# A change to a kernel

A Trainium2 kernel in raw Bass. Each change is traced through the code before it is run; then its result is given, and at the end why.

## The inputs

The reference program's inputs, by name, type and shape:

~~~text
x: float32 [12500, 32]
src: int32 [200000]
dst: int32 [200000]
edge_attr_10: float32 [200000, 10]
edge_attr_3: float32 [200000, 3]
edge_weight: float32 [200000]
L0_gnn_W1: float32 [10, 16]
L0_gnn_W2: float32 [16, 896]
L1_gnn_attn_w: float32 [64]
~~~

## The kernel

This version passes the check below. Parts that the changes do not touch are left out, as marked.

~~~python
import concourse.bass as bass
from concourse import mybir
from contextlib import ExitStack
def gnn_resnorm_kernel(nc, x, src, dst, emb, vec, weight, W1, W2, attn, out):
    f32 = mybir.dt.float32
    f32r = mybir.dt.float32r
    i32 = mybir.dt.int32
    ALU = mybir.AluOpType
    ACT = mybir.ActivationFunctionType
    AX = mybir.AxisListType
    N, DIM = x.shape
    E = src.shape[0]
    NEMB, HID = W1.shape
    P = 125
    PG = 128
    PS = 112
    EP = E // P
    NP = N // P
    assert P * EP == E and P * NP == N
    C = 40
    PAIRS = EP // (2 * C)
    GT = 4
    GW = GT * P
    GC = C // GT
    G2 = 2 * GC
    PW = 2 * GT
    PC = C // PW
    RING = 2 * PC
# ... lines 29 to 32 left out
    KF = 32
    SD = 48
    EW = 2 * SD
# ... lines 36 to 40 left out
    ZW = E * DIM // (PG * NZ)
    assert ZW * PG * NZ == E * DIM and ZW == E // 64
    NSB = E // SB
    ZROW = E + 200
    PAD = 256
    R1 = DIM + 2
# ... lines 47 to 49 left out
    PW_S, PW_V, INV3 = 0.17677669529663687, 0.25, 0.5773502691896258
    KS = PW_S / HID ** 0.5
# ... lines 52 to 66 stand in the diff
    MAGIC = 1.5 * 2.0 ** 23
    FAR = 2.0 ** 100
    def edges(ap, width):
        return ap.rearrange("(p c) f -> p c f", c=EP) if width > 1 else ap.rearrange("(p c) -> p c", c=EP)
# ... lines 71 to 78 stand in the diff
            return ctx.enter_context(nc.sbuf_tensor(name, shape, dt))
        def sem(name):
            return ctx.enter_context(nc.semaphore(name))
        def dram(name, shape, dt=f32):
            return nc.dram_tensor(name, shape, dt, kind="Internal").ap()
        dstf_d = dram("dstf_d", (NSB, SB))
        end_d = dram("end_d", (N + 1, 1))
        xd_d = dram("xd_d", (E, DIM))
        sd_d = dram("sd_d", (E, 1))
        dir_d = dram("dir_d", (E, 3))
        keep_d = dram("keep_d", (E,))
        y0_d = dram("y0_d", (E + PAD, DIM))
        y1_d = dram("y1_d", (E + PAD, R1))
# ... lines 92 to 98 stand in the diff
        red = sb("red", [128, 3 * 32])
        attn_b = sb("attn_b", [P, 2 * DIM])
# ... lines 101 to 104 left out
        first_i = sb("first_i", [PG, NP], i32)
        last_i = sb("last_i", [PG, NP], i32)
# ... lines 107 to 115 left out
        iot = sb("iot", [128, NG4])
        G_ps = [ctx.enter_context(nc.psum_tensor(f"G_ps{i}", [128, 1024], f32)) for i in range(2)]
        T_ps = [ctx.enter_context(nc.psum_tensor(f"T_ps{i}", [128, 512], f32)) for i in range(2)]
        R_ps = ctx.enter_context(nc.psum_tensor("R_ps", [128, 512], f32))
        Y_ps = ctx.enter_context(nc.psum_tensor("Y_ps", [128, 512], f32))
        src_i = sb("src_i", [PG, EP], i32)
        idx = sb("idx", [PG, RING * PW], i32)
        edge = sb("edge", [PG, RING * PW * EW])
        edge_c = edge[:, :].rearrange("p (c f) -> p c f", f=EW)
        all_sems = {}
        def S(name):
            if name not in all_sems:
                all_sems[name] = sem(name)
            return all_sems[name]
        with ExitStack() as st:
            def sbt(name, shape, dt=f32):
                return st.enter_context(nc.sbuf_tensor(name, shape, dt))
# ... lines 133 to 143 left out
            NF = 8
# ... lines 145 to 154 left out
            zeros = sbt("zeros", [PG, ZW])
            w2x = sbt("w2x", [HID, NR * MO * NQ * KF])
            xp = sbt("xp", [PG, NP * DIM])
# ... lines 158 to 162 left out
            partf = sbt("partf", [P, 1])
            endh = sbt("endh", [P, 1])
# ... lines 165 to 171 stand in the diff
            ssel, psel, ksel = [sq[:, a * NSEL:(a + 1) * NSEL] for a in range(3)]
            selT = [blkbuf[0:SELB, a * 4 * P:(a + 1) * 4 * P] for a in range(2)]
            with nc.Block() as block:
                @block.sync
                def _(sp):
                    by_rows(sp, dst_i[:, :], edges(dst, 1), S("a_dst"))
                    sp.wait_ge(S("a_idxz"), 2)
                    by_rows(sp, src_i[0:P, :], edges(src, 1), S("a_src"))
                    sp.dma_start(prev_i[1:P, :], dst.rearrange("(p c) -> p c", c=EP)[0:P - 1, EP - 1:EP], allow_slow_non_contiguous=True).then_inc(S("a_prev"), 16)
                    sp.wait_ge(S("a_zero"), 1)
                    sp.wait_ge(S("a_tab"), 32)
                    for i in range(NZ):
                        sp.dma_start(xd_d.rearrange("e f -> (e f)").rearrange("(p w) -> p w", p=PG)[:, i * ZW:(i + 1) * ZW], zeros[:, :]).then_inc(S("a_xd0"), 16)
                    sp.dma_start(end_d[0:1, :], zeros[0:1, 0:1]).then_inc(S("a_end"), 16)
                    sp.dma_start(w2s[:, :], W2).then_inc(S("a_w"), 16)
                    sp.dma_start(attn_b[:, :], attn.rearrange("(a f) -> a f", a=1).broadcast_to([P, 2 * DIM])).then_inc(S("a_w"), 16)
                    sp.wait_ge(S("a_wh0"), 1)
                    for row, k0, k1 in ((2 * KF + 8, 0, 8), (2 * KF + 24, 8, NEMB)):
                        sp.dma_start(w1x[row:row + k1 - k0, :].rearrange("k (w j) -> k w j", j=HID),
                                     W1[k0:k1, :].rearrange("k (w j) -> k w j", w=1).broadcast_to([k1 - k0, MO, HID])).then_inc(S("a_w1"), 16)
                    by_rows(sp, dirv[:, :], vec.rearrange("(p c) f -> p (c f)", c=EP), S("a_vec"))
                    sp.dma_start(sd_d.rearrange("e a -> (e a)").rearrange("(p w) -> p w", p=64), zeros[0:64, 0:E // 64]).then_inc(S("a_pad"), 16)
                    sp.dma_start(y0_d[E:E + PAD, :].rearrange("(a b) f -> a (b f)", a=64), zeros[0:64, 0:4 * DIM]).then_inc(S("a_pad"), 16)
                    sp.dma_start(y1_d[E:E + PAD, :].rearrange("(a b) f -> a (b f)", a=64), zeros[0:64, 0:4 * R1]).then_inc(S("a_pad"), 16)
# ... lines 196 to 209 left out
                def _(pool):
# ... lines 211 to 239 left out
                    nc.gpsimd.indirect_dma_start(out=hx_keep[:, :], out_offset=None, in_=xp_d,
                                                 in_offset=bass.IndirectOffsetOnAxis(head_i[:, :], 0)).then_inc(S("a_hx"), 16)
                    pool.wait_ge(S("a_src"), 32)
                    def early(i):
                        for c in range(i * PW, (i + 1) * PW):
                            nc.gpsimd.indirect_dma_start(out=edge_c[:, c, 8:8 + DIM], out_offset=None, in_=xp_d,
                                                         in_offset=bass.IndirectOffsetOnAxis(src_i[:, c:c + 1], 0)).then_inc(S(f"b_gx{i}"), 16)
# ... lines 247 to 274 left out
                def _(dve):
                    n = [0]
                    def step(ins):
                        n[0] += 1
                        ins.then_inc(S("a_dve"), 1)
                        dve.wait_ge(S("a_dve"), n[0])
# ... lines 281 to 359 left out
                    V.tensor_tensor(dirv[:, :].rearrange("p (c a) -> p c a", a=3), dirv[:, :].rearrange("p (c a) -> p c a", a=3),
                                    rn[:, :].rearrange("p (c a) -> p c a", a=1).broadcast_to([P, EP, 3]), ALU.mult).then_inc(S("a_dir"), 1)
# ... lines 362 to 368 left out
                    step(V.tensor_scalar(t1[:, 0:1], partf[:, :], float(EP), float(EP), ALU.mult, ALU.add))
                    step(V.tensor_tensor(t1[:, 1:2], endh[:, :], t1[:, 0:1], ALU.is_le))
                    step(V.tensor_scalar(t1[:, 2:3], partf[:, :], float(E + 1), None, ALU.add))
# ... lines 372 to 374 left out
                    dve.wait_ge(S("a_iota"), 3)
                    step(V.tensor_copy(iot[:, :], iot_i[:, :]))
# ... lines 377 to 385 stand in the diff
                    dve.wait_ge(S("a_sel"), 1)
                    V.scalar_tensor_tensor(ksel[:, :], psel[:, :], -float(KL), ssel[:, :], ALU.mult, ALU.add).then_inc(S("a_sel"), 1)
                @block.scalar
                def _(act):
                    by_rows(act, xn[:, :], x.rearrange("(p k) f -> p (k f)", k=NP), S("a_x"))
                    act.wait_ge(S("a_dstf"), 1)
                    act.sem_inc(S("go"), 1)
                    by_rows(act, dstf_d.rearrange("a b -> (a b)").rearrange("(p c) -> p c", c=EP), dstf[:, 1:], S("a_dstd"))
                    act.wait_ge(S("a_xp"), 2)
                    act.sem_inc(S("go"), 1)
# ... lines 396 to 409 left out
                def _(pe):
# ... lines 411 to 413 left out
                    for a in range(2):
                        last = nc.tensor.matmul(G_ps[0][0:P, a * 512:a * 512 + NSB // 2], ones[0:P, 0:P], blkbuf[0:P, a * NSB // 2:(a + 1) * NSB // 2], start=True, stop=True)
# ... lines 416 to 419 left out
                    for o in range(NR * MO):
                        last = nc.tensor.transpose(G_ps[0][:, o * HID:(o + 1) * HID], w2x[:, o * 128:(o + 1) * 128], ident[0:HID, 0:HID])
# ... lines 422 to 425 left out
                    for a in range(2):
                        for b in range(4):
                            last = nc.tensor.transpose(T_ps[a][0:SELB, b * P:(b + 1) * P], (psel, ksel)[a][:, b * SELB:(b + 1) * SELB], ident[0:P, 0:P])
                        last.then_inc(S("a_selp"), 1)
        with ExitStack() as st:
            def sbt(name, shape, dt=f32):
                return st.enter_context(nc.sbuf_tensor(name, shape, dt))
# ... lines 433 to 435 left out
            HW = NQ * KF
            xv = two("xv", C * DIM)
            xt = sbt("xt", [P, DIM * C1])
            ds = two("ds", DIM * C1)
            em = two("em", C * NEMB)
            dr = two("dr", C * 3)
            kp = two("kp", 8 * C1)
# ... lines 443 to 446 left out
            HL = [sbt(f"HL{h}", [P, PW * HW]) for h in range(2)]
# ... lines 448 to 453 left out
            Z = two("Z", C1 * DIM)
            zr = sbt("zr", [P, C * DIM])
# ... lines 456 to 478 left out
            with nc.Block() as block:
# ... lines 480 to 483 left out
                        sp.sem_inc(S("go"), 1)
                    def load(ch, h):
                        if later(ch):
                            hold(S("b_al"), ch * PC - PC)
                            hold(S("b_em"), ch * 2 - 2)
                            hold(S("b_sp"), ch * NPC - NPC)
                            hold(S("b_fs"), ch * NPC - NPC)
                        by_rows(sp, xv[h][:, :], xd_d.rearrange("(p c) f -> p (c f)", c=EP)[:, bass.ds(ch * C * DIM, C * DIM)], S(f"b_ld{h}"))
                        by_rows(sp, em[h][:, :], emb.rearrange("(p c) f -> p (c f)", c=EP)[:, bass.ds(ch * C * NEMB, C * NEMB)], S(f"b_ld{h}"))
                        by_rows(sp, dr[h][:, :], dir_d.rearrange("(p c) f -> p (c f)", c=EP)[:, bass.ds(ch * C * 3, C * 3)], S(f"b_ld{h}"))
                        by_rows(sp, kp[h][:, :].rearrange("p (a c) -> p a c", c=C1)[:, :, 1:],
                                edges(keep_d, 1)[:, bass.ds(ch * C, C)].rearrange("p (a c) -> p a c", a=1).broadcast_to([P, 8, C]), S(f"b_ld{h}"))
# ... lines 496 to 502 left out
                    def store(ch):
                        hold(S("b_zr"), ch * NPC + NPC)
                        by_rows(sp, y0_d[0:E, :].rearrange("(p c) f -> p (c f)", c=EP)[:, bass.ds(ch * C * DIM, C * DIM)], zr[:, :], S("b_st"))
                    def turn(t, first=False, last=False):
                        for h in range(2):
                            ch = t * 2 + h
                            if not last:
                                load(ch + 2, h)
                            if not (first and h == 0) and not (last and h == 1):
                                load_post(ch + 1, 1 - h, t + h)
                            if not (first and h == 0):
                                store(ch - 1)
# ... lines 515 to 527 left out
                        pool.sem_inc(S("go"), 1)
# ... lines 529 to 531 left out
                    def turn(t):
                        fixed = isinstance(t, int)
                        for s in range(RING):
                            p = t * RING + s
                            for c in range(PW):
                                pace(p, c)
                                i = s * PW + c
                                if c == 0 and not fixed:
                                    nc.gpsimd.tensor_copy(idx[:, i:i + PW], src_i[:, bass.ds((p + RING) * PW, PW)]).then_inc(S("b_ix"), 1)
                                    hold(S("b_ix"), p - RING + 1)
                                col = src_i[:, (p + RING) * PW + c:(p + RING) * PW + c + 1] if fixed else idx[:, i:i + 1]
                                nc.gpsimd.indirect_dma_start(out=edge_c[:, i, 8:8 + DIM], out_offset=None, in_=xp_d,
                                                             in_offset=bass.IndirectOffsetOnAxis(col, 0)).then_inc(S(f"b_gx{s}"), 16)
# ... lines 545 to 694 left out
                        pe.sem_inc(S("go"), 1)
# ... lines 696 to 698 left out
                    def turn(t, first=False, last=False):
                        for g in range(G2):
                            n, k = t * G2 + g, g % 2
                            g2, p2 = (g + 2) % G2, t * RING + (g + 2) // 2
                            m, b = t * RING + g // 2 - 1, (g // 2 - 1) % 2
                            sums_due = not (first and g < 2)
                            round1(n, k)
                            if k == 0 and not (first and g < 4):
                                back(m - 1)
                            if not (last and g >= G2 - 2):
                                transposes(n + 2, g2, p2)
                            round2(n, k)
                            if not (last and g == G2 - 1):
                                hidden(n + 1, 1 - k)
                            if sums_due:
                                for u in ((0, 1), (2,))[k]:
                                    sum_round(m, b, u)
# ... lines 716 to 727 left out
                def _(dve):
# ... lines 729 to 795 left out
                    def sums(i, ch, h):
                        if i == 0:
                            dve.wait_ge(S("b_cs"), ch + 1)
                            dve.wait_ge(S("b_o"), ch * PC + PC)
                            if later(ch):
                                dve.wait_ge(S("b_zr"), ch * NPC - NPC)
                        part = slice(i * 8 * C1, (i + 1) * 8 * C1)
                        V.tensor_tensor_scan(out=Z[h][:, part], data0=kpp[h][:, :], data1=O[h][:, part],
                                             initial=0.0, op0=ALU.mult, op1=ALU.add).then_inc(S(f"b_z{h}"), 1)
                    def turn(t, first=False, last=False):
                        for g in range(G2):
# ... lines 807 to 824 left out
                            if k == 1:
                                q = (g + 5) // 2
                                more = not (last and q >= RING)
# ... lines 828 to 861 left out
                    dve.wait_ge(S("b_z1"), PAIRS * NPC)
                    V.tensor_copy(hx_keep[:, :], cols(Z[1])[:, C, :]).then_inc(S("tail"), 1)
                    dve.wait_ge(S("tail"), 1)
        NPIECE = 4
        KP = NP // NPIECE
# ... lines 867 to 869 left out
        def layer_norm(dve, step, i, v, out_v, sq_t, st, base):
            V = nc.vector
            vv, oo, sq = piece_of(v, i, DIM), piece_of(out_v, i, DIM), piece_of(sq_t, i, DIM)
            mean, var, rs = [st[:, j * NP + i * KP:j * NP + (i + 1) * KP] for j in range(3)]
            bc = lambda a: a.rearrange("p (k f) -> p k f", f=1).broadcast_to([P, KP, DIM])
# ... lines 875 to 881 left out
            step(V.reciprocal(rs, rs))
# ... lines 883 to 888 stand in the diff
            fixr = sbt("fixr", [P, DIM])
            ng = sbt("ng", [PG, NP * DIM])
# ... lines 891 to 901 stand in the diff
                return tbl[:, i * GS:(i + 1) * GS].rearrange("p (k f) -> p f k", k=KL)
            with nc.Block() as block:
# ... lines 904 to 907 left out
                def _(pool):
                    nc.gpsimd.indirect_dma_start(out=fixr[:, :], out_offset=None, in_=y0_d,
                                                 in_offset=bass.IndirectOffsetOnAxis(fix_i[:, :], 0)).then_inc(S("fixr"), 16)
                    pool.wait_ge(S("fix"), 1)
                    nc.gpsimd.indirect_dma_start(out=y0_d, out_offset=bass.IndirectOffsetOnAxis(fix_i[:, :], 0),
                                                 in_=fixr[:, :], in_offset=None).then_inc(S("fixr"), 16)
                    pool.wait_ge(S("fixr"), 32)
# ... lines 915 to 930 stand in the diff
                    n = [0]
                    def step(ins):
                        n[0] += 1
# ... lines 934 to 939 stand in the diff
                                    -1.0, FAR, ALU.add, ALU.mult).then_inc(S("c_far"), 1)
# ... lines 941 to 946 left out
                    for i in range(NPIECE):
                        dve.wait_ge(S(f"ng{i}"), 16 * KP)
# ... lines 949 to 951 left out
                        bc = lambda a: a.rearrange("p (k f) -> p k f", k=1).broadcast_to([P, KP, DIM])
                        V.tensor_copy(x1v[:, :, 0:DIM], x1)
                        step(V.tensor_tensor(sq, x1, bc(attn_b[:, DIM:2 * DIM]), ALU.mult))
                        V.tensor_reduce(sd[0:P, i * KP:(i + 1) * KP], sq, AX.X, ALU.add).then_inc(S("c_sd"), 1)
                        dve.wait_ge(S("c_sd"), i + 1)
                        step(V.tensor_tensor(sq, x1, bc(attn_b[:, 0:DIM]), ALU.mult))
                        V.tensor_reduce(x1v[:, :, DIM:DIM + 1], sq, AX.X, ALU.add).then_inc(S("c_x1e"), 1)
                    for i in range(NG4):
# ... lines 960 to 965 stand in the diff
                    act.wait_ge(S("c_far"), 2)
                    act.wait_ge(S("c_tbl"), 16 * NG4 + 16)
                    for i in range(NG4):
# ... lines 969 to 974 stand in the diff
                    by_rows(sp, sdt_d.rearrange("(p k) a -> p (k a)", k=NP), sd[0:P, :], S("c_sdt"))
                    sp.wait_ge(S("c_x1e"), NPIECE)
                    by_rows(sp, tab_d[0:N, :].rearrange("(p k) f -> p (k f)", k=NP), x1e[:, :], S("c_tab"))
                    sp.wait_ge(S("c_tab"), 48)
                    sp.wait_ge(S("c_far"), 2)
                    for i in range(NG4):
                        lo = R3 if i == NG4 - 1 else 0
                        hi = 127 if i == NG4 - 1 else 128
                        sp.dma_start(tbl[lo:hi, i * GS:(i + 1) * GS],
                                     tab_d.rearrange("(r k) f -> r (k f)", k=KL)[i * 128:i * 128 + hi - lo, :]).then_inc(S("c_tbl"), 16)
                    sp.dma_start(tbl[127:128, (NG4 - 1) * GS:], tab_d.rearrange("(r k) f -> r (k f)", k=KL)[HI - 1:HI, :]).then_inc(S("c_tbl"), 16)
                    sp.wait_ge(S("c_sdt"), 32)
        with ExitStack() as st:
            def sbt(name, shape, dt=f32):
                return st.enter_context(nc.sbuf_tensor(name, shape, dt))
            def two(name, w, dt=f32):
                return [sbt(f"{name}_{h}", [P, w], dt) for h in range(2)]
# ... lines 992 to 1006 stand in the diff
            sdf = two("sdf", C)
# ... lines 1008 to 1012 left out
            FS = T1 // 3
            dec = sbt("dec", [P, FS * C1])
# ... lines 1015 to 1077 stand in the diff
                        act.wait_ge(S("d_exp"), t * 4 + h * 2 + 1)
                        act.sem_inc(S("go"), 1)
                        for c in range(C):
# ... lines 1081 to 1133 stand in the diff
                            ins.then_inc(S("d_dve"), 1)
                            dve.wait_ge(S("d_dve"), t * 2 * STEPS + h * STEPS + n[0])
                        g = gx[h][0:P, :].rearrange("p (c f) -> p c f", f=T1)
                        dve.wait_ge(S(f"d_ld{h}"), t * 64 + 64)
                        V.tensor_scalar(rst[:, :], kp[h][:, :], -1.0, BIG, ALU.add, ALU.mult)
# ... lines 1139 to 1146 stand in the diff
                                                  initial=mx[1 - h][:, C:C + 1], op0=ALU.add, op1=ALU.max))
                        V.tensor_tensor(ex[:, 0:C], ee[:, :], mx[h][:, 1:C + 1], ALU.subtract)
                        step(V.tensor_tensor(ex[:, C:2 * C], mx[h][:, 0:C], mx[h][:, 1:C + 1], ALU.subtract))
                        V.memset(one[:, :], 0.0).then_inc(S("d_pre"), 1)
                        V.tensor_copy(wxv[:, 0, :], Zv[1 - h][:, C, :])
                        dve.wait_ge(S("d_exp"), t * 4 + h * 2 + 2)
                        rows = lambda a: a.rearrange("p (f c) -> p f c", f=1).broadcast_to([P, FS, C])
# ... lines 1154 to 1160 stand in the diff
                        dve.sem_inc(S("go"), 1)
                        for i in range(3):
                            part = slice(i * FS * C1, (i + 1) * FS * C1)
                            last = V.tensor_tensor_scan(out=Z[h][:, part], data0=dec[:, :], data1=wx[:, part], initial=0.0, op0=ALU.mult, op1=ALU.add)
                        last.then_inc(S(f"d_z{h}"), 1)
                        dve.wait_ge(S(f"d_z{h}"), t + 1)
                    one = sbt("one_d", [P, 1])
                    V.tensor_copy(sdf[1][:, C - 1:C], hsd[:, :]).then_inc(S("d_init"), 1)
                    V.memset(mx[1][:, C:C + 1], -BIG).then_inc(S("d_init"), 1)
# ... lines 1170 to 1196 stand in the diff
        both.close()
        with ExitStack() as st:
            def sbt(name, shape, dt=f32):
                return st.enter_context(nc.sbuf_tensor(name, shape, dt))
            fixr = sbt("fixr1", [P, R1])
# ... lines 1202 to 1205 left out
            ng = sbt("ng1", [PG, NP * R1])
# ... lines 1207 to 1209 left out
            with nc.Block() as block:
                @block.tensor
                def _(pe):
                    pe.wait_ge(S("e_dm"), 1)
                    nc.tensor.matmul(R_ps[0:P, 0:P], ones[0:P, 0:P], dm[:, :], start=True, stop=True).then_inc(S("e_mrow"), 1)
                    pe.wait_ge(S("e_dm"), 2)
                    nc.tensor.matmul(Y_ps[0:P, 0:P], ones[0:P, 0:P], dm[:, :], start=True, stop=True).then_inc(S("e_mrow"), 1)
# ... lines 1217 to 1219 left out
                def _(pool):
                    nc.gpsimd.indirect_dma_start(out=fixr[:, :], out_offset=None, in_=y1_d,
                                                 in_offset=bass.IndirectOffsetOnAxis(fix_i[:, :], 0)).then_inc(S("fixr"), 16)
                    pool.wait_ge(S("fix"), 2)
                    nc.gpsimd.indirect_dma_start(out=y1_d, out_offset=bass.IndirectOffsetOnAxis(fix_i[:, :], 0),
                                                 in_=fixr[:, :], in_offset=None).then_inc(S("fixr"), 16)
                    pool.wait_ge(S("fixr"), 64)
                    for k in range(NP):
                        nc.gpsimd.indirect_dma_start(out=ng[:, k * R1:(k + 1) * R1], out_offset=None, in_=y1_d,
                                                     in_offset=bass.IndirectOffsetOnAxis(last_i[:, k:k + 1], 0)).then_inc(S(f"ng{k // KP}"), 16)
# ... lines 1230 to 1232 left out
                    def step(ins):
                        n[0] += 1
                        ins.then_inc(S("e_dve"), 1)
                        dve.wait_ge(S("e_dve"), n[0])
# ... lines 1237 to 1297 left out
~~~

## The check

Each version is built for the chip and then run in the instruction-level simulator with its race detector on. The run must end, and the outputs must be finite and agree with the reference within bounds. A version can fail by a data race, a semaphore race, a deadlock, NaN or inf, wrong values, a read of memory that it has not written, or a refusal by the build. The simulator fills memory that was never written with NaN and refuses most reads of bytes that still belong to an earlier tile.

## Change 1, to the kernel above

~~~diff
--- before.py
+++ after.py
@@ -52,15 +52,19 @@
     KV = PW_V / HID ** 0.5
     C121 = 1.5 ** 0.5
     XCS = (11, 12)
-    XCP = sum(XCS)
+    NB = len(XCS)
+    XCB = sum(XCS)
+    ITERS = 2 * PAIRS // NB
     CGS = tuple(C - w for w in XCS)
+    EXB = (12, 11, 6)
+    E0 = sum(EXB)
+    assert ITERS * NB == 2 * PAIRS and NB % 2 == 0 and E0 == CGS[0] and len(EXB) % 2 == 1
     NG4 = 4
     KL = 26
     HI = -(-N // KL)
     R3 = 31
     assert 128 * (NG4 - 1) + 128 - R3 >= HI and R3 >= KL
-    XPS = tuple(w * P for w in XCS)
-    XPM = max(XPS)
+    XPM = max(XCS + EXB) * P
     FU = 17
     GS = KL * (DIM + 1)
     PE2 = P + 1
@@ -71,8 +75,12 @@
     def by_rows(eng, out_rows, in_rows, done):
         for r in (slice(0, PS), slice(PS, P)):
             eng.dma_start(out_rows[r], in_rows[r]).then_inc(done, 16)
-    def cols_before(ch, h, t):
-        return t * XCP + (XCS[0] if h else 0)
+    def cols_before(u, pos):
+        return E0 + u * XCB + sum(XCS[:pos])
+    def after(u, pos, d):
+        return u + (pos + d) // NB, (pos + d) % NB
+    def pair_of(u, pos):
+        return u * (NB // 2) + pos // 2
     ctx = ExitStack()
     with ctx:
         def sb(name, shape, dt=f32):
@@ -92,7 +100,8 @@
         tab_d = dram("tab_d", (HI * KL, DIM + 1))
         xp_d = dram("xp_d", (N, DIM))
         sdt_d = dram("sdt_d", (N, 1))
-        sel_d = dram("sel_d", (2, PAIRS * XCP, P))
+        NSEL = -(-(E0 + ITERS * XCB) // 4) * 4
+        sel_d = dram("sel_d", (2, NSEL, P))
         ident = sb("ident", [128, 128])
         ones = sb("ones", [128, 128])
         wst = sb("wst", [128, NR * 128])
@@ -165,7 +174,6 @@
             idx1 = sbt("idx1", [P, 1], i32)
             t1 = sbt("t1", [P, 4])
             tn = sbt("tn", [P, 4 * NP])
-            NSEL = PAIRS * XCP
             SELB = NSEL // 4
             iot_i = sbt("iot_i", [128, NG4], i32)
             iot_s = sbt("iot_s", [128, 1])
@@ -377,9 +385,11 @@
                     step(V.tensor_scalar(iot_s[:, :], iot[:, 0:1], float(R3), float(128 * (NG4 - 1) - R3), ALU.is_ge, ALU.mult))
                     step(V.tensor_tensor(iot[:, NG4 - 1:NG4], iot[:, 0:1], iot_s[:, :], ALU.add))
                     dve.wait_ge(S("a_src"), 32)
-                    for h in range(2):
-                        step(V.tensor_copy(ssel[:, :].rearrange("p (t c) -> p t c", c=XCP)[:, :, h * XCS[0]:h * XCS[0] + XCS[h]],
-                                           src_i[0:P, :].rearrange("p (t h c) -> p t h c", h=2, c=C)[:, :, h, CGS[h]:C]))
+                    step(V.memset(ssel[:, E0 + ITERS * XCB - 1:NSEL], 0.0))
+                    step(V.tensor_copy(ssel[:, 0:E0], src_i[0:P, 0:E0]))
+                    for pos in range(NB):
+                        step(V.tensor_copy(ssel[:, E0:E0 + ITERS * XCB].rearrange("p (u c) -> p u c", c=XCB)[:, :, sum(XCS[:pos]):sum(XCS[:pos + 1])],
+                                           src_i[0:P, :].rearrange("p (u h c) -> p u h c", h=NB, c=C)[:, :, pos, CGS[pos]:C]))
                     step(V.tensor_scalar(psel[:, :], ssel[:, :], 1.0 / KL, -(KL - 1) / (2.0 * KL), ALU.mult, ALU.add))
                     step(V.tensor_scalar(psel[:, :], psel[:, :], MAGIC, None, ALU.add))
                     V.tensor_scalar(psel[:, :], psel[:, :], -MAGIC, None, ALU.add).then_inc(S("a_sel"), 1)
@@ -883,6 +893,37 @@
             step(V.tensor_tensor(oo, vv, bc(rs), ALU.mult))
         both = ExitStack()
         tb = [both.enter_context(nc.sbuf_tensor(f"tb{l}", [128, NG4 * GS], f32r)) for l in range(2)]
+        hot = [both.enter_context(nc.sbuf_tensor(f"hot_{h}", [128, NG4 * XPM + 2], f32r)) for h in range(2)]
+        ab = [both.enter_context(nc.sbuf_tensor(f"ab_{g}", [128, XPM], f32)) for g in range(2)]
+        niot = both.enter_context(nc.sbuf_tensor("niot", [128, NG4], f32))
+        sd = both.enter_context(nc.sbuf_tensor("sd", [PG, NP], f32))
+        nodes = [edge[:, h * XPM:(h + 1) * XPM] for h in range(2)]
+        nodek = [edge[:, (2 + h) * XPM:(3 + h) * XPM] for h in range(2)]
+        NEX = len(EXB)
+        def load_nodes(sp, batch, q, width, b):
+            hi, k = [sel_d[a].rearrange("i p -> (i p)")[bass.ds(q * P, width * P)].rearrange("(a f) -> a f", a=1) for a in range(2)]
+            sp.dma_start(nodes[b][:, 0:width * P], hi.broadcast_to([128, width * P])).then_inc(S(f"d_nd{b}"), 16)
+            for a, r0, r1 in ((hi, R3, 127), (hi, 127, 128), (k, 0, 16), (k, 16, R3)):
+                sp.dma_start(nodek[b][r0:r1, 0:width * P], a.broadcast_to([r1 - r0, width * P])).then_inc(S(f"d_nd{b}"), 16)
+        def one_hot(act, batch, loaded, free_at, width, b):
+            w = width * P
+            act.wait_ge(S(f"d_nd{b}"), loaded * 80)
+            act.sem_inc(S("go"), 1)
+            if not isinstance(free_at, int) or free_at > 0:
+                act.wait_ge(S("d_col"), free_at)
+                act.sem_inc(S("go"), 1)
+            def distance(g):
+                if g >= 2 or not isinstance(batch, int) or batch > 0:
+                    act.wait_ge(S("d_hot"), batch * NG4 + g - 1)
+                nc.scalar.activation(ab[g % 2][:, 0:w], nodek[b][:, 0:w] if g == NG4 - 1 else nodes[b][:, 0:w], ACT.Abs, bias=niot[:, g:g + 1]).then_inc(S("d_ab"), 1)
+            def equal(g):
+                act.wait_ge(S("d_ab"), batch * NG4 + g + 1)
+                nc.scalar.activation(hot[b][:, g * XPM:g * XPM + w], ab[g % 2][:, 0:w], ACT.Relu, bias=ones[:, 0:1], scale=-1.0).then_inc(S("d_hot"), 1)
+            distance(0)
+            for g in range(NG4):
+                if g + 1 < NG4:
+                    distance(g + 1)
+                equal(g)
         with ExitStack() as st:
             def sbt(name, shape, dt=f32):
                 return st.enter_context(nc.sbuf_tensor(name, shape, dt))
@@ -891,11 +932,17 @@
             sqb = sbt("sqb", [P, NP * DIM])
             stt = sbt("stt", [P, 3 * NP])
             x1e = sbt("x1e", [P, NP * (DIM + 1)])
-            sd = sbt("sd", [PG, NP])
             tbl = sbt("tbl", [128, NG4 * GS])
             PADR = HI * KL - N
             ZPW = PADR * (DIM + 1) // (PG - P)
             assert ZPW * (PG - P) == PADR * (DIM + 1) and ZPW <= NP
+            def scatter_sd(pool, k0, k1):
+                for k in range(k0, k1):
+                    if k % KP == 0:
+                        pool.wait_ge(S("c_sd"), k // KP + 1)
+                    nc.gpsimd.indirect_dma_start(out=sd_d, out_offset=bass.IndirectOffsetOnAxis(first_i[:, k:k + 1], 0),
+                                                 in_=sd[:, k:k + 1], in_offset=None,
+                                                 bounds_check=E - 1, oob_is_err=False).then_inc(S("c_sdw"), 16)
             def by_feature(ap, i):
                 return ap[:, i * GS:(i + 1) * GS].rearrange("p (f k) -> p f k", k=KL)
             def by_node(i):
@@ -915,16 +962,10 @@
                     for k in range(NP):
                         nc.gpsimd.indirect_dma_start(out=ng[:, k * DIM:(k + 1) * DIM], out_offset=None, in_=y0_d,
                                                      in_offset=bass.IndirectOffsetOnAxis(last_i[:, k:k + 1], 0)).then_inc(S(f"ng{k // KP}"), 16)
-                    for k in range(NP):
-                        if k % KP == 0:
-                            pool.wait_ge(S("c_sd"), k // KP + 1)
-                        nc.gpsimd.indirect_dma_start(out=sd_d, out_offset=bass.IndirectOffsetOnAxis(first_i[:, k:k + 1], 0),
-                                                     in_=sd[:, k:k + 1], in_offset=None,
-                                                     bounds_check=E - 1, oob_is_err=False).then_inc(S("c_sdw"), 16)
+                    scatter_sd(pool, 0, KP)
                     pool.wait_ge(S("c_sdt"), 32)
                     nc.gpsimd.indirect_dma_start(out=hsd[:, :], out_offset=None, in_=sdt_d,
                                                  in_offset=bass.IndirectOffsetOnAxis(head_i[:, :], 0)).then_inc(S("c_hsd"), 16)
-                    pool.wait_ge(S("c_sdw"), 16 * NP)
                     pool.wait_ge(S("c_hsd"), 16)
                 @block.vector
                 def _(dve):
@@ -934,6 +975,9 @@
                         ins.then_inc(S("c_dve"), 1)
                         dve.wait_ge(S("c_dve"), n[0])
                     V = nc.vector
+                    V.tensor_scalar(niot[:, :], iot[:, :], -1.0, None, ALU.mult).then_inc(S("d_init"), 1)
+                    for h in range(2):
+                        V.memset(hot[h][:, NG4 * XPM:].bitcast(f32), 0.0).then_inc(S("d_init"), 1)
                     V.memset(sd[:, :], 0.0).then_inc(S("c_far"), 1)
                     dve.wait_ge(S("c_far"), 1)
                     V.tensor_scalar(by_node(NG4 - 1)[0:32], ident[0:32, 0:KL].rearrange("p (f k) -> p f k", f=1).broadcast_to([32, DIM + 1, KL]),
@@ -960,6 +1004,9 @@
                         low_part(i)
                 @block.scalar
                 def _(act):
+                    act.wait_ge(S("d_init"), 3)
+                    for i in range(2):
+                        one_hot(act, i, 1, 0, EXB[i], (i + 1) % 2)
                     for i in range(NPIECE):
                         act.wait_ge(S("ln_var"), i + 1)
                         nc.scalar.activation(stt[:, 2 * NP + i * KP:2 * NP + (i + 1) * KP], stt[:, NP + i * KP:NP + (i + 1) * KP], ACT.Sqrt).then_inc(S("ln_std"), 1)
@@ -969,6 +1016,8 @@
                         nc.scalar.activation(by_feature(tb[0], i), by_node(i), ACT.Copy).then_inc(S("c_hi"), 1)
                 @block.sync
                 def _(sp):
+                    for i in range(2):
+                        load_nodes(sp, i, sum(EXB[:i]), EXB[i], (i + 1) % 2)
                     sp.wait_ge(S("c_far"), 1)
                     sp.dma_start(tab_d[N:HI * KL, :].rearrange("k f -> (k f)").rearrange("(p w) -> p w", p=PG - P), sd[P:PG, 0:ZPW]).then_inc(S("c_tab"), 16)
                     sp.wait_ge(S("c_sd"), NPIECE)
@@ -992,15 +1041,12 @@
             T1 = DIM + 1
             idx = [sbt(f"idxb_{h}", [PG, C], i32) for h in range(2)]
             gx = [sbt(f"gxb_{h}", [PG, C * T1]) for h in range(2)]
-            hot = [sbt(f"hot_{h}", [128, NG4 * XPS[h] + 2], f32r) for h in range(2)]
-            nodes = [edge[:, h * XPM:h * XPM + XPS[h]] for h in range(2)]
-            nodek = [edge[:, (2 + h) * XPM:(2 + h) * XPM + XPS[h]] for h in range(2)]
             FUS = ((0, FU, FU * KL), (FU, T1, (T1 - FU) * KL))
             SLOTS = [(G_ps[0][:, 0:512], G_ps[0][:, 512:1024]), (G_ps[1][:, 0:512], G_ps[1][:, 512:1024]),
                      (T_ps[0][:, :], T_ps[1][:, :]), (R_ps[:, :], Y_ps[:, :])]
             NS = len(SLOTS)
-            LATE = XCP % NS
-            assert LATE == NS - 1 and XCS[0] >= LATE
+            assert XCB % NS in (0, NS - 1) and XCS[0] >= NS
+            LATE = NS - 1 if XCB % NS else 0
             sdr = two("sdr", C)
             kp = two("kpb", C)
             rst = sbt("rst", [P, C])
@@ -1015,63 +1061,83 @@
             wx = sbt("wx", [P, T1 * C1])
             Z = two("Zb", T1 * C1)
             zr = two("zrb", C * R1)
+            def gathers(u, pos):
+                same = [w for i, w in enumerate(CGS) if i % 2 == pos % 2]
+                return 16 * (u * sum(same) + sum(same[:pos // 2 + 1]))
             wxv = wx[:, :].rearrange("p (f c) -> p c f", c=C1)
             Zv = [z[:, :].rearrange("p (f c) -> p c f", c=C1) for z in Z]
             with nc.Block() as block:
                 @block.sync
                 def _(sp):
-                    def load_nodes(ch, h, t):
-                        if not isinstance(ch, int):
-                            sp.wait_ge(S("d_hot"), ch * NG4 - NG4)
+                    def nodes_of(u, pos):
+                        batch = NEX + u * NB + pos
+                        if not isinstance(batch, int) or batch > NEX:
+                            sp.wait_ge(S("d_hot"), batch * NG4 - NG4)
                             sp.sem_inc(S("go"), 1)
-                        hi, k = [sel_d[a].rearrange("i p -> (i p)")[bass.ds(cols_before(ch, h, t) * P, XPS[h])].rearrange("(a f) -> a f", a=1) for a in range(2)]
-                        sp.dma_start(nodes[h], hi.broadcast_to([128, XPS[h]])).then_inc(S(f"d_nd{h}"), 16)
-                        for a, r0, r1 in ((hi, R3, 127), (hi, 127, 128), (k, 0, 16), (k, 16, R3)):
-                            sp.dma_start(nodek[h][r0:r1], a.broadcast_to([r1 - r0, XPS[h]])).then_inc(S(f"d_nd{h}"), 16)
-                    def load(ch, h, t):
-                        sp.wait_ge(S(f"d_gx{h}"), t * 16 * CGS[h])
+                        load_nodes(sp, batch, cols_before(u, pos), XCS[pos], pos % 2)
+                    def load_index(u, pos):
+                        ch, t, b = u * NB + pos, pair_of(u, pos), pos % 2
+                        sp.wait_ge(S(f"d_gx{b}"), gathers(u, pos - 2) if pos >= 2 else gathers(u - 1, pos + NB - 2))
                         sp.sem_inc(S("go"), 1)
-                        sp.wait_ge(S(f"d_wx{h}"), t)
+                        sp.wait_ge(S(f"d_wx{b}"), t)
                         sp.sem_inc(S("go"), 1)
-                        by_rows(sp, idx[h][0:P, :], edges(src, 1)[:, bass.ds(ch * C, C)], S(f"d_idx{h}"))
-                        by_rows(sp, sdr[h][:, :], sd_d.rearrange("(p c) a -> p (c a)", c=EP)[:, bass.ds(ch * C, C)], S(f"d_ld{h}"))
-                        by_rows(sp, kp[h][:, :], edges(keep_d, 1)[:, bass.ds(ch * C, C)], S(f"d_ld{h}"))
-                    def store(ch, h, t):
-                        sp.wait_ge(S(f"d_zr{h}"), t * 2 + 2)
-                        by_rows(sp, y1_d[0:E, :].rearrange("(p c) f -> p (c f)", c=EP)[:, bass.ds(ch * C * R1, C * R1)], zr[h][:, :], S(f"d_st{h}"))
+                        load_first(ch, b)
+                        load_sd(ch, b)
+                    def load_first(ch, b):
+                        by_rows(sp, idx[b][0:P, :], edges(src, 1)[:, bass.ds(ch * C, C)], S(f"d_idx{b}"))
+                        by_rows(sp, kp[b][:, :], edges(keep_d, 1)[:, bass.ds(ch * C, C)], S(f"d_ld{b}"))
+                    def load_sd(ch, b):
+                        by_rows(sp, sdr[b][:, :], sd_d.rearrange("(p c) a -> p (c a)", c=EP)[:, bass.ds(ch * C, C)], S(f"d_ld{b}"))
+                    def store(u, pos):
+                        ch, t, b = u * NB + pos, pair_of(u, pos), pos % 2
+                        sp.wait_ge(S(f"d_zr{b}"), t * 2 + 2)
+                        by_rows(sp, y1_d[0:E, :].rearrange("(p c) f -> p (c f)", c=EP)[:, bass.ds(ch * C * R1, C * R1)], zr[b][:, :], S(f"d_st{b}"))
                     sp.wait_ge(S("d_idxz"), 2)
                     for h in range(2):
-                        load(h, h, 0)
-                        load_nodes(h, h, 0)
-                    with sp.Fori(0, PAIRS - 1) as t:
-                        for h in range(2):
-                            load_nodes(t * 2 + h + 2, h, t + 1)
-                            store(t * 2 + h, h, t)
-                            load(t * 2 + h + 2, h, t + 1)
+                        load_first(h, h)
+                    load_nodes(sp, NEX - 1, sum(EXB[:-1]), EXB[-1], 1)
+                    nodes_of(0, 0)
+                    nodes_of(0, 1)
+                    sp.wait_ge(S("c_sdw"), 16 * NP)
                     for h in range(2):
-                        store(2 * PAIRS - 2 + h, h, PAIRS - 1)
+                        load_sd(h, h)
+                    def turn(u, last=False):
+                        for pos in range(NB):
+                            more = not (last and pos + 2 >= NB)
+                            if more:
+                                nodes_of(*after(u, pos, 2))
+                            store(u, pos)
+                            if more:
+                                load_index(*after(u, pos, 2))
+                    with sp.Fori(0, ITERS - 1) as u:
+                        turn(u)
+                    turn(ITERS - 1, last=True)
                     for h in range(2):
                         sp.wait_ge(S(f"d_st{h}"), 32 * PAIRS)
                 @block.gpsimd
                 def _(pool):
                     for h in range(2):
                         nc.gpsimd.memset(idx[h][:, :], 0).then_inc(S("d_idxz"), 1)
-                    def fetch(t, first=False):
-                        for h in range(2):
-                            pool.wait_ge(S(f"d_idx{h}"), t * 32 + 32)
+                    pool.sem_inc(S("d_gx0"), 16 * CGS[0])
+                    scatter_sd(pool, KP, NP)
+                    def fetch(u, first=False):
+                        for pos in range(1 if first else 0, NB):
+                            b = pos % 2
+                            pool.wait_ge(S(f"d_idx{b}"), pair_of(u, pos) * 32 + 32)
                             pool.sem_inc(S("go"), 1)
-                            if not (first and h == 0):
-                                pool.wait_ge(S("d_col"), cols_before(t * 2 + h, h, t) - 1)
-                                pool.sem_inc(S("go"), 1)
-                            for c in range(CGS[h]):
-                                nc.gpsimd.indirect_dma_start(out=gx[h][:, c * T1:(c + 1) * T1], out_offset=None, in_=tab_d,
-                                                             in_offset=bass.IndirectOffsetOnAxis(idx[h][:, c:c + 1], 0)).then_inc(S(f"d_gx{h}"), 16)
+                            for c in range(CGS[pos]):
+                                nc.gpsimd.indirect_dma_start(out=gx[b][:, c * T1:(c + 1) * T1], out_offset=None, in_=tab_d,
+                                                             in_offset=bass.IndirectOffsetOnAxis(idx[b][:, c:c + 1], 0)).then_inc(S(f"d_gx{b}"), 16)
                     fetch(0, first=True)
-                    with pool.Fori(1, PAIRS) as t:
-                        fetch(t)
+                    with pool.Fori(1, ITERS) as u:
+                        fetch(u)
                 @block.scalar
                 def _(act):
-                    def chunk(h, t):
+                    def hot_of(u, pos):
+                        before = cols_before(*after(u, pos, -1)) if pos > 0 or not isinstance(u, int) or u > 0 else E0 - EXB[-1]
+                        one_hot(act, NEX + u * NB + pos, pair_of(u, pos) + 2 + pos % 2, before, XCS[pos], pos % 2)
+                    def chunk(u, pos, more=True):
+                        h, t = pos % 2, pair_of(u, pos)
                         act.wait_ge(S("d_pre"), t * 2 + h + 1)
                         nc.scalar.activation(wx[:, DIM * C1 + 1:T1 * C1], ex[:, 0:C], ACT.Exp).then_inc(S("d_exp"), 1)
                         nc.scalar.activation(ex[:, C:2 * C], ex[:, C:2 * C], ACT.Exp).then_inc(S("d_exp"), 1)
@@ -1081,53 +1147,61 @@
                             last = nc.scalar.activation(wxv[:, 1 + c, 0:DIM], gx[h][0:P, c * T1:c * T1 + DIM], ACT.Copy,
                                                         scale=wx[:, DIM * C1 + 1 + c:DIM * C1 + 2 + c])
                         last.then_inc(S(f"d_wx{h}"), 1)
+                        if more:
+                            hot_of(*after(u, pos, 2))
                         act.wait_ge(S(f"d_st{h}"), t * 32)
                         act.sem_inc(S("go"), 1)
                         zo = zr[h][:, :].rearrange("p (c f) -> p c f", f=R1)
                         nc.scalar.activation(zo[:, :, DIM + 1], mx[h][:, 1:C1], ACT.Copy).then_inc(S(f"d_zr{h}"), 1)
                         act.wait_ge(S(f"d_z{h}"), t + 1)
                         nc.scalar.activation(zo[:, :, 0:T1], Zv[h][:, 1:], ACT.Copy).then_inc(S(f"d_zr{h}"), 1)
-                    with act.Fori(0, PAIRS) as t:
-                        for h in range(2):
-                            chunk(h, t)
+                    one_hot(act, NEX - 1, 2, EXB[0], EXB[-1], 1)
+                    hot_of(0, 0)
+                    hot_of(0, 1)
+                    with act.Fori(0, ITERS - 1) as u:
+                        for pos in range(NB):
+                            chunk(u, pos)
+                    for pos in range(NB):
+                        chunk(ITERS - 1, pos, more=pos + 2 < NB)
                 @block.tensor
                 def _(pe):
-                    def column(ch, h, j, t):
-                        q = cols_before(ch, h, t) + j
-                        i = h * XCS[0] + j
-                        if j == 0:
-                            pe.wait_ge(S("d_hot"), ch * NG4 + NG4)
-                        pe.wait_ge(S("d_red"), q * 2 + (4 if i < LATE else 2))
+                    def column(q, i, b, j, late):
+                        pe.wait_ge(S("d_red"), q * 2 + (4 if late else 2))
                         slot = SLOTS[i % NS]
                         for l in range(2):
                             for g in range(NG4):
                                 for (f0, f1, w), ps in zip(FUS, slot):
-                                    last = nc.tensor.matmul(ps[0:PE2, 0:w], hot[h][:, g * XPS[h] + j * P:g * XPS[h] + j * P + PE2],
+                                    last = nc.tensor.matmul(ps[0:PE2, 0:w], hot[b][:, g * XPM + j * P:g * XPM + j * P + PE2],
                                                             tb[l][:, g * GS + f0 * KL:g * GS + f0 * KL + w], start=(l == 0 and g == 0), stop=(l == 1 and g == NG4 - 1))
                         last.then_inc(S("d_col"), 1)
-                    with pe.Fori(0, PAIRS) as t:
-                        for h in range(2):
-                            for j in range(XCS[h]):
-                                column(t * 2 + h, h, j, t)
+                    for e in range(NEX):
+                        pe.wait_ge(S("d_hot"), e * NG4 + NG4)
+                        for j in range(EXB[e]):
+                            q = sum(EXB[:e]) + j
+                            column(q, q - E0, (e + 1) % 2, j, False)
+                    with pe.Fori(0, ITERS) as u:
+                        for pos in range(NB):
+                            pe.wait_ge(S("d_hot"), (NEX + u * NB + pos) * NG4 + NG4)
+                            for j in range(XCS[pos]):
+                                i = sum(XCS[:pos]) + j
+                                column(cols_before(u, pos) + j, i, pos % 2, j, i < LATE)
                 @block.vector
                 def _(dve):
                     V = nc.vector
                     STEPS = 6
                     FIRST = 4
-                    def one_hot(ch, h, t):
-                        dve.wait_ge(S(f"d_nd{h}"), t * 80 + 80)
-                        if not isinstance(ch, int):
-                            dve.wait_ge(S("d_col"), cols_before(ch - 1, 1 - h, t - 1 + h))
-                        for g in range(NG4):
-                            V.tensor_scalar(hot[h][:, g * XPS[h]:(g + 1) * XPS[h]], nodek[h] if g == NG4 - 1 else nodes[h], iot[:, g:g + 1], None,
-                                            ALU.is_equal).then_inc(S("d_hot"), 1)
-                    def pick(ch, h, j, t):
-                        dve.wait_ge(S("d_col"), cols_before(ch, h, t) + j + 1)
-                        slot = SLOTS[(h * XCS[0] + j) % NS]
-                        for (f0, f1, w), ps in zip(FUS, slot):
-                            V.tensor_reduce(gx[h][0:P, (CGS[h] + j) * T1 + f0:(CGS[h] + j) * T1 + f1],
+                    def pick(q, i, b, c):
+                        dve.wait_ge(S("d_col"), q + 1)
+                        for (f0, f1, w), ps in zip(FUS, SLOTS[i % NS]):
+                            V.tensor_reduce(gx[b][0:P, c * T1 + f0:c * T1 + f1],
                                             ps[0:P, 0:(f1 - f0) * KL].rearrange("p (f k) -> p f k", k=KL), AX.X, ALU.max).then_inc(S("d_red"), 1)
-                    def chunk(h, t):
+                    def picks(u, pos, middle=None):
+                        for j in range(XCS[pos]):
+                            if j == FIRST and middle:
+                                sums(*middle)
+                            pick(cols_before(u, pos) + j, sum(XCS[:pos]) + j, pos % 2, CGS[pos] + j)
+                    def chunk(u, pos):
+                        h, t = pos % 2, pair_of(u, pos)
                         n = [0]
                         def step(ins):
                             n[0] += 1
@@ -1139,8 +1213,8 @@
                         V.tensor_copy(mx[h][:, 0:1], mx[1 - h][:, C:C + 1])
                         step(V.tensor_tensor_scan(out=sdf[h][:, :], data0=kp[h][:, :], data1=sdr[h][:, :],
                                                   initial=sdf[1 - h][:, C - 1:C], op0=ALU.mult, op1=ALU.add))
-                        dve.wait_ge(S(f"d_gx{h}"), t * 16 * CGS[h] + 16 * CGS[h])
-                        dve.wait_ge(S("d_red"), cols_before(t * 2 + h, h, t) * 2 + 2 * XCS[h] + 2 * NS)
+                        dve.wait_ge(S(f"d_gx{h}"), gathers(u, pos))
+                        dve.wait_ge(S("d_red"), cols_before(u, pos) * 2 + 2 * XCS[pos] + 2 * NS)
                         step(V.tensor_tensor(lk[:, :], sdf[h][:, :], g[:, :, DIM], ALU.add))
                         step(V.scalar_tensor_tensor(ee[:, :], lk[:, :], 0.01, lk[:, :], ALU.mult, ALU.max))
                         step(V.tensor_tensor_scan(out=mx[h][:, 1:C + 1], data0=rst[:, :], data1=ee[:, :],
@@ -1154,7 +1228,8 @@
                         step(V.scalar_tensor_tensor(dec[:, :].rearrange("p (f c) -> p f c", c=C1)[:, :, 1:], rows(ex[:, C:2 * C]), 1.0,
                                                     rows(kp[h][:, :]), ALU.min, ALU.mult))
                         assert n[0] == STEPS
-                    def sums(h, t):
+                    def sums(u, pos):
+                        h, t = pos % 2, pair_of(u, pos)
                         dve.wait_ge(S(f"d_wx{h}"), t + 1)
                         dve.sem_inc(S("go"), 1)
                         dve.wait_ge(S(f"d_zr{h}"), t * 2)
@@ -1170,27 +1245,19 @@
                     V.memset(Z[1][:, :], 0.0).then_inc(S("d_init"), 1)
                     V.memset(dec[:, :], 0.0).then_inc(S("d_init"), 1)
                     V.memset(one[:, :], 0.0).then_inc(S("d_red"), 2 * NS)
-                    for h in range(2):
-                        V.memset(hot[h][:, NG4 * XPS[h]:].bitcast(f32), 0.0).then_inc(S("d_init"), 1)
-                    dve.wait_ge(S("d_init"), 6)
-                    for h in range(2):
-                        one_hot(h, h, 0)
-                    for j in range(XCS[0]):
-                        pick(0, 0, j, 0)
-                    with dve.Fori(0, PAIRS - 1) as t:
-                        for h in range(2):
-                            chunk(h, t)
-                            one_hot(t * 2 + h + 2, h, t + 1)
-                            for j in range(XCS[1 - h]):
-                                if j == FIRST:
-                                    sums(h, t)
-                                pick(t * 2 + h + 1, 1 - h, j, t + h)
-                    chunk(0, PAIRS - 1)
-                    sums(0, PAIRS - 1)
-                    for j in range(XCS[1]):
-                        pick(2 * PAIRS - 1, 1, j, PAIRS - 1)
-                    chunk(1, PAIRS - 1)
-                    sums(1, PAIRS - 1)
+                    dve.wait_ge(S("d_init"), 7)
+                    for x in range(E0):
+                        pick(x, x - E0, 0, x)
+                    picks(0, 0)
+                    with dve.Fori(0, ITERS - 1) as u:
+                        for pos in range(NB):
+                            chunk(u, pos)
+                            picks(*after(u, pos, 1), middle=(u, pos))
+                    for pos in range(NB):
+                        chunk(ITERS - 1, pos)
+                        if pos + 1 < NB:
+                            picks(ITERS - 1, pos + 1)
+                        sums(ITERS - 1, pos)
                     V.tensor_copy(tail1[:, 0:T1], Zv[1][:, C, :]).then_inc(S("tail"), 1)
                     V.tensor_copy(tail1[:, T1:R1], mx[1][:, C:C1]).then_inc(S("tail"), 1)
                     dve.wait_ge(S("tail"), 3)
~~~

### Trace

1. Hunks in order.
   - Constants: `NB`=2, `XCB`=23, `ITERS`=`PAIRS`, `CGS`=(29,28), `EXB`=(12,11,6), `E0`=29, `XPM`=12*125=1500. `XPS` (1375, 1500) goes.
   - Helpers: `cols_before` is rewritten, `after` and `pair_of` are new.
   - `NSEL` becomes the round-up to a multiple of 4 of 29+23*ITERS, and `sel_d` is sized by it.
   - `ssel` fill: a memset of the tail, a copy of the first 29 columns, then two strided copies.
   - `both` now holds `hot` (stride `XPM`), `ab`, `niot` and `sd`; `nodes` and `nodek` lie in `edge`. One-hots move from Vector `is_equal` to Scalar Abs and Relu, with `d_ab`, `d_hot`, `d_nd`.
   - The `sd` scatter is split across two blocks on `c_sdw`.
   - Phase c gains two early one-hot batches and their loads.
   - Phase d: sync, pool, scalar, PE and Vector loops are rewritten; chunk 0 gets all its columns from PE.

2. Constants. `E0 == CGS[0]` holds as 29=29, `NB % 2` is 0, and `len(EXB)` is 3. `XCB % NS` = 23%4 = 3 = NS-1, so `LATE`=3. `edge` has 10*8*96 = 7680 floats per partition against 4*1500 = 6000 used, so it fits.

3. `ssel`. The memset starts one column inside the real region, at 29+23*ITERS-1, so it is never empty; the later copy for `pos`=1 overwrites that column, and `step` waits between them. Columns 0..28 take `src_i` columns 0..28; the rest take `CGS[pos]:C`, widths 11 and 12. All of `NSEL` is written.

4. PSUM slots. Extras use i=q-29: q=0 gives slot 3, q=28 gives slot 3, then i=0 gives slot 0. `d_red` starts at 8 and each pick adds 2. A slot last used at q-4 needs 8+2(q-3)=2q+2, the plain wait. At a later turn i=0 reuses the slot of i=20, which is q-3, and needs 2q+4, the late wait. i=3 reuses i=19, q-7, which is covered. On the first turn the late wait is merely stricter. No bank is shared by a live write and read.

5. `d_nd` counts. Batch 0 is b=1, batch 1 is b=0, batch 2 is b=1, then `(0,0)` is b=0 and `(0,1)` is b=1. The waits are 80, 80, 160, then `pair_of+2+pos%2` gives 2 (160) and 3 (240). For u=1 they are 3 and 4. Five DMAs of 16 make each 80, so they match.

6. Reload of `nodes`. `nodes_of(0,1)` is batch 4 and waits `d_hot` 12, so batches 0 to 2 are done and `nodes[1]` is free. Batch 5 waits 16, so batch 3, the last user of buffer 0, is done. Batch 2 loads in the new block, after batch 0 was consumed in the earlier one, provided that the block end joins the engines.

7. Reuse of `hot`. Batch 2 waits `d_col` 12 (columns 0..11 done). `hot_of(0,0)` waits 29-6=23, which covers e1. `hot_of(0,1)` waits 29. `hot_of(1,0)` waits `cols_before(0,1)`=40, and `hot_of(1,1)` waits 52. Each is the end of the buffer's previous batch.

8. `ab`. `distance(2)` waits `d_hot` batch*4+1, so `equal(0)` has read `ab[0]`. In the next batch `distance(0)` waits batch*4-1, so `equal(2)` is done, and `distance(1)` waits batch*4. `equal` waits its own `d_ab`. Relu(1-|x-i|) is 1 or 0 for integers. `niot` is behind `d_init` 3. These are sound.

9. What does PE read from `hot`? The stationary slice is `hot[b][:, g * XPM + j * P:g * XPM + j * P + PE2]` with `PE2` = 126, one column more than a node block. The old stride was `XPS[h]`, exactly the width, so the 126th column of the last block was the next group's first column, or for g=3 the two cleared tail elements.
   With the new stride, take e0: width 12, b=1, j=11, g=0 reads 1375..1500. Column 1500 is group 1's first, written, and PE waits for all four groups. For g=3 the slice ends at 6000, in the cleared tail. Fine.
   Take e1: width 11, b=0, j=10, g=0 reads 1250..1375. The writer is `hot[b][:, g * XPM:g * XPM + w]` with w=1375, so it fills 0..1374. Who writes column 1375 of `hot[0]`?

10. Writers of `hot[0]`: the memset `hot[h][:, NG4 * XPM:]`, columns 6000 and 6001; batch 1, width 11; and every `(u,0)`, width `XCS[0]`=11. Batches of width 12 all go to b=1. So columns 1375, 2875, 4375 and 5875 of `hot[0]` have no writer, and the Scalar activation of g=1 begins at 1500. The first PE read is extra column q=22. `hot[1]` does not suffer: e2 with width 6 reads column 750, written by e0.

11. Does the read matter? It feeds PSUM partition 125, while `pick` reads only `ps[0:P]`, partitions 0..124. A matmul computes `lhsT.T @ rhs`, so an unwritten stationary column spoils only its own output row. The output values would survive, but PE still reads bytes of `hot[0]` that hold NaN or an earlier tensor's data. The check counts that read itself as a failure. Every schedule reaches it.

12. Index load. `fetch(0, first=True)` skips pos 0, so no instruction waits `d_idx0` at 32. `load_index(1,0)` rewrites `idx[0]` after `d_gx0` 464 and `d_wx0` 1, neither of which rests on a wait for `d_idx0`; `d_gx0` 464 comes from `pool.sem_inc`. The Trainium skill (DMA: Bandwidth & Descriptors) says that two DMAs on one queue are not ordered in their writes. These two writes are therefore not ordered by the queue itself, nor by a wait on `d_idx0`. Whether the detector orders one queue's DMAs is not shown.

13. Rest of pool and sync. `gathers(0,0)`=464 equals the `sem_inc`; `gathers(1,0)`=928 after 29 more gathers. The removed `d_col` wait only paced, since `d_wx` guards `gx`. `c_sdw` reaches 16*NP over both blocks before `load_sd`. `d_ld` is still 64 per chunk.

14. Vector. `d_init` is 3 from phase c plus 4 here (sdf, mx, Z, dec), so 7 is right. `pick(x, x - E0, 0, x)` fills `gx[0]` columns 0..28 and `picks(0,0)` fills 29..39. The last trip drops `hot_of` for both positions, and sync drops loads likewise. No cycle appears: batch 2 needs d_col 12, which PE reaches from batch 0 alone.

15. Space: `hot` grows slightly, and `ab` adds 12000 bytes; the total cannot be formed, as allocations are left out.

16. Ranking. First met and certain is PE's read of column 1375 of `hot[0]` at q=22. The `idx[0]` double write comes at chunk 2 and depends on the detector. The forecast is a failure by a read of unwritten memory, with NaN confined to an unused PSUM row as the alternative reading.

Verdict before the run: it reads memory that it has not written, or goes out of bounds (chance of passing: 10 in 100).

### Result

The version read memory that it had not written, or went out of bounds.

~~~text
RuntimeError: Attempt to read data for sbuf tensor hot_0 (id: 111) accessed memory that's potentially conflicting with
  - drp_0 (line 442, 
~~~

## Trying a fix

Steps 9 to 11 found this. The message names `hot_0`: its columns 1375, 2875, 4375 and 5875 lie between the 1375-wide writes and the stride of 1500, so they still hold bytes of earlier tensors, those of `drp_0` at column 1375. The message is cut after "(line 442,". Clearing both whole buffers covers every gap.

~~~diff
--- before.py
+++ after.py
@@ -978,5 +978,5 @@
                     V.tensor_scalar(niot[:, :], iot[:, :], -1.0, None, ALU.mult).then_inc(S("d_init"), 1)
                     for h in range(2):
-                        V.memset(hot[h][:, NG4 * XPM:].bitcast(f32), 0.0).then_inc(S("d_init"), 1)
+                        V.memset(hot[h][:, :].bitcast(f32), 0.0).then_inc(S("d_init"), 1)
                     V.memset(sd[:, :], 0.0).then_inc(S("c_far"), 1)
                     dve.wait_ge(S("c_far"), 1)
~~~

The memset owns every column of both buffers, and Scalar waits `d_init` 3 before its first one-hot, so PE meets written bytes behind `d_hot`. No count and no size changes. The risk is the doubt of step 12 that this one hid: the first load of `idx[0]` has no waiter on `d_idx0` before `load_index(1,0)` writes it again. That makes a failure by a race somewhat likelier than a pass. Chance of passing: 40 in 100.

The patched version stopped with an error in the simulator.

~~~text
RuntimeError: Attempt to update semaphore #236 d_gx0 in software dma but it must start at 0 and instead its value is 464
~~~

### A second try, on top of the first

The read of `hot_0` is gone, and a fault that it hid now shows. Chunk 0 takes no gathers, so `pool.sem_inc(S("d_gx0"), 16 * CGS[0])` adds 16*29=464 to keep `gathers` unchanged. The first software DMA on `d_gx0`, in `fetch`, then finds 464 where 0 is required. The change added that increment. The counter must start at 0, so `gathers` has to leave out chunk 0's 29 columns for buffer 0: `gathers(0,0)` becomes 0 and `gathers(1,0)` 464, for both its users. The printed code pre-counts no other software DMA semaphore. `load_index(1,0)` then waits for a count of 0, and as before no wait on `d_idx0` stands between the first load of `idx[0]` and its write, step 12's doubt, so Sync waits `d_idx0` 32 first.

~~~diff
--- before.py
+++ after.py
@@ -1064,5 +1064,5 @@
             def gathers(u, pos):
                 same = [w for i, w in enumerate(CGS) if i % 2 == pos % 2]
-                return 16 * (u * sum(same) + sum(same[:pos // 2 + 1]))
+                return 16 * (u * sum(same) + sum(same[:pos // 2 + 1]) - (0 if pos % 2 else CGS[0]))
             wxv = wx[:, :].rearrange("p (f c) -> p c f", c=C1)
             Zv = [z[:, :].rearrange("p (f c) -> p c f", c=C1) for z in Z]
@@ -1100,4 +1100,5 @@
                     nodes_of(0, 1)
                     sp.wait_ge(S("c_sdw"), 16 * NP)
+                    sp.wait_ge(S("d_idx0"), 32)
                     for h in range(2):
                         load_sd(h, h)
@@ -1119,5 +1120,4 @@
                     for h in range(2):
                         nc.gpsimd.memset(idx[h][:, :], 0).then_inc(S("d_idxz"), 1)
-                    pool.sem_inc(S("d_gx0"), 16 * CGS[0])
                     scatter_sd(pool, KP, NP)
                     def fetch(u, first=False):
~~~

Only gathers now move `d_gx0`: 464 after turn 1, 928 after turn 2, as the new `gathers` says. A wait for 0 passes at once, and the reload of `gx[0]` stays behind `d_wx0`. The wait on `d_idx0` needs only loads already issued, and the next increment comes after it, so it adds neither a cycle nor a semaphore race. The first run stopped before most of this block, so a further hidden fault is the main risk. Chance of passing: 77 in 100.

The patched version passed the check.

The pass confirms the patched version in the simulator; it was not run on a chip. Clearing `hot` supplies written bytes, and `gathers` counts only real gathers, so the patch cures both reported faults. It keeps all that the change set out to do; `hot_1` needed no full clearing. No run tested the `d_idx0` wait alone. The first try forecast a likely race; a refusal of `d_gx0` came instead.

## Why change 1 failed

The first deciding rule is the simulator's: a plain matmul's read of bytes that still belong to another tensor is refused, whatever becomes of the result. Before the change, the stride `XPS[h]` equalled the written width, so the extra column was the next group's first or the cleared tail.

The second rule is that a semaphore must be 0 when a software DMA first updates it. The run's second message enforces it, and the Trainium skill (DMA: Bandwidth & Descriptors) asks for a dedicated semaphore that is 0 at first DMA use. Before the change only gathers raised `d_gx0`.

On a chip. The output values should survive the first fault (not run): by the code and the skill's `lhsT.T @ rhs`, column 125 feeds only output partition 125, and `pick` reads `ps[0:P]`, 0..124.

The trace in hindsight. The forecast was right about how the version would fail. Steps 9 and 10 decided it and hold. Step 11 rightly held that the check counts the read itself as a failure. The result rules out the alternative reading that step 16 kept open: the read is refused, although its output row is unused.

Step 13 matched `gathers(0,0)` with the `sem_inc`, which holds as arithmetic, but did not ask whether a software DMA may start on a semaphore already raised. The run after the first try showed that it may not.

Step 12's double load of `idx[0]` stands in the failing version's code. The patched version waits for `d_idx0` at 32 before the reload. Step 6 rested on how a block ends, and step 15's space total on left-out allocations; the patched version built and passed with both as they are.

To carry over. When a buffer's group stride is widened to a shared maximum, check every slice that reads past its block: the spill column that used to be the next group's data may now fall in a gap that the narrower batches leave unwritten. When work is skipped, take it out of the count that its waiters expect; do not raise a software DMA's semaphore by hand before its first use.
